# Final linear stage: interleaving the output scaling with the fp8 rounding rounds on the Vector engine

A Trainium2 kernel in raw Bass, reviewed for correctness before it was run.

## The reference

~~~python
import numpy as np
import jax
import jax.numpy as jnp
def _softmax(x, axis=-1):
    return jax.nn.softmax(x, axis=axis)
def _gelu(x):
    return jax.nn.gelu(x, approximate=True)
def _silu(x):
    return jax.nn.silu(x)
def _sigmoid(x):
    return jax.nn.sigmoid(x)
def _layernorm(x, axis=-1, eps=1e-05):
    m = jnp.mean(x, axis=axis, keepdims=True)
    v = jnp.var(x, axis=axis, keepdims=True)
    return (x - m) / jnp.sqrt(v + eps)
def _scatter_add(tgt, idx, src, axis=0):
    return tgt.at[idx].add(src)
def _segment_sum(src, seg, n):
    return jax.ops.segment_sum(src, seg, n)
kernel_name = 'mk_flamingo_gated_d2_seqx_r4_421506'
def setup_inputs(seed: int=0):
    np.random.seed(seed)
    _w = jnp.asarray
    def _rec_inputs():
        import jax
        import jax.numpy as jnp
        _rk = jax.random.key(seed)
        x = -0.0002928 + 1 * jax.random.normal(jax.random.fold_in(_rk, 1), (16, 128, 256), jnp.float32)
        _lenS = 128 - jax.random.randint(jax.random.fold_in(_rk, 7), (16,), 0, max(1, 128 // 4) + 1, jnp.int32)
        _lenS2 = 128 - jax.random.randint(jax.random.fold_in(_rk, 8), (16,), 0, max(1, 128 // 4) + 1, jnp.int32)
        _ctx_1024P = jax.random.normal(jax.random.fold_in(_rk, 11), (16, 16, 256), jnp.float32)
        _ctx_1024c = jax.random.dirichlet(jax.random.fold_in(_rk, 511), 0.3 * jnp.ones((16,), jnp.float32), (16, 128))
        _ctx_1024t = jnp.einsum('bsk,bkd->bsd', _ctx_1024c, _ctx_1024P)
        _ctx_1024t = _ctx_1024t * jax.lax.rsqrt(jnp.mean(jnp.square(_ctx_1024t)) + 1e-12) * 0.953939
        ctx_1024 = -1.39393e-06 + 0.999914 * (_ctx_1024t + 0.3 * jax.random.normal(jax.random.fold_in(_rk, 611), (16, 128, 256), jnp.float32))
        itok_BxSx2_0_63 = jax.random.randint(jax.random.fold_in(_rk, 12), (16, 128, 2), 0, 64, jnp.int32)
        _g = jax.random.normal(jax.random.fold_in(_rk, 9001), (2, 2), jnp.float32)
        _g = jnp.sign(_g) * jnp.maximum(jnp.abs(_g), 1.0) + (_g == 0) * 1.0
        g_xattn = _g[0]
        g_ffn = _g[1]
        return (x, ctx_1024, itok_BxSx2_0_63, g_xattn, g_ffn)
    x, ctx_1024, itok_BxSx2_0_63, g_xattn, g_ffn = _rec_inputs()
    def _L0_xattn_setup():
        import jax, jax.numpy as jnp
        import numpy as np
        ROPE_BASE = 100.0
        def _rope1d(tok, pos1d, base=ROPE_BASE):
            d = tok.shape[-1]
            inv_freq = 1.0 / base ** (jnp.arange(0, d, 2, dtype=jnp.float32) / d)
            ang = pos1d.astype(jnp.float32)[..., None] * inv_freq
            ang = jnp.concatenate([ang, ang], axis=-1)
            cos = jnp.cos(ang)[:, None]
            sin = jnp.sin(ang)[:, None]
            x1, x2 = jnp.split(tok, 2, axis=-1)
            rot = jnp.concatenate([-x2, x1], axis=-1)
            return tok * cos + rot * sin
        def _rope2d(tok, pos):
            ty, tx = jnp.split(tok, 2, axis=-1)
            ty = _rope1d(ty, pos[..., 0])
            tx = _rope1d(tx, pos[..., 1])
            return jnp.concatenate([ty, tx], axis=-1)
        key = jax.random.key(seed)
        ks = jax.random.split(key, 16)
        B, Nq, Nk, dim, H = (2, 512, 512, 256, 16)
        s = dim ** (-0.5)
        inp = {'query': jax.random.normal(ks[0], (B, Nq, dim), jnp.float32), 'key': jax.random.normal(ks[1], (B, Nk, dim), jnp.float32), 'value': jax.random.normal(ks[2], (B, Nk, dim), jnp.float32), 'Wq': jax.random.normal(ks[3], (dim, dim), jnp.float32) * s, 'bq': jnp.zeros((dim,), jnp.float32), 'Wk': jax.random.normal(ks[4], (dim, dim), jnp.float32) * s, 'bk': jnp.zeros((dim,), jnp.float32), 'Wv': jax.random.normal(ks[5], (dim, dim), jnp.float32) * s, 'bv': jnp.zeros((dim,), jnp.float32), 'Wp': jax.random.normal(ks[6], (dim, dim), jnp.float32) * s, 'bp': jnp.zeros((dim,), jnp.float32), 'qpos': jax.random.randint(ks[7], (B, Nq, 2), 0, 64, jnp.int64 if jax.config.jax_enable_x64 else jnp.int32), 'kpos': jax.random.randint(ks[8], (B, Nk, 2), 0, 64, jnp.int64 if jax.config.jax_enable_x64 else jnp.int32), 'num_cls': 1}
        return inp
    _L0_xattn_all = _L0_xattn_setup()
    _L0_xattn_in = {k: v for k, v in _L0_xattn_all.items() if k in ('Wq', 'bq', 'Wk', 'bk', 'Wv', 'bv', 'Wp', 'bp')}
    del _L0_xattn_all
    def _L0_ffn_setup():
        import jax, jax.numpy as jnp
        import numpy as np
        B, T, C, I, E = (4, 512, 256, 704, 7)
        def _swiglu(h, w1, w2, w3):
            return jax.nn.silu(h @ w1.T) * (h @ w3.T) @ w2.T
        key = jax.random.key(seed)
        ks = jax.random.split(key, 9)
        sc_c = 1.0 / np.sqrt(C)
        sc_i = 1.0 / np.sqrt(I)
        return {'x': jax.random.normal(ks[0], (B, T, C), jnp.float32), 'router_w': jax.random.normal(ks[1], (E, C), jnp.float32) * sc_c, 'routing_bias': jnp.zeros((E,), jnp.float32), 'sw1': jax.random.normal(ks[2], (I, C), jnp.float32) * sc_c, 'sw2': jax.random.normal(ks[3], (C, I), jnp.float32) * sc_i, 'sw3': jax.random.normal(ks[4], (I, C), jnp.float32) * sc_c, 'ew1': jax.random.normal(ks[5], (E, I, C), jnp.float32) * sc_c, 'ew2': jax.random.normal(ks[6], (E, C, I), jnp.float32) * sc_i, 'ew3': jax.random.normal(ks[7], (E, I, C), jnp.float32) * sc_c}
    _L0_ffn_all = _L0_ffn_setup()
    _L0_ffn_in = {k: v for k, v in _L0_ffn_all.items() if k in ('router_w', 'routing_bias', 'sw1', 'sw2', 'sw3', 'ew1', 'ew2', 'ew3')}
    del _L0_ffn_all
    def _L1_xattn_setup():
        import jax, jax.numpy as jnp
        import numpy as np
        EPS = 1e-05
        def layer_norm(x, g, b):
            mu = jnp.mean(x, axis=-1, keepdims=True)
            var = jnp.var(x, axis=-1, keepdims=True)
            return (x - mu) * jax.lax.rsqrt(var + EPS) * g + b
        key = jax.random.key(seed)
        ks = jax.random.split(key, 8)
        dim, heads, dim_head = (256, 16, 64)
        inner = heads * dim_head
        b, n, m = (8, 1024, 64)
        s = dim ** (-0.5)
        return {'x': jax.random.normal(ks[0], (b, n, dim), jnp.float32), 'latents': jax.random.normal(ks[1], (b, m, dim), jnp.float32), 'ln_m_g': jnp.ones((dim,), jnp.float32), 'ln_m_b': jnp.zeros((dim,), jnp.float32), 'ln_l_g': jnp.ones((dim,), jnp.float32), 'ln_l_b': jnp.zeros((dim,), jnp.float32), 'Wq': jax.random.normal(ks[2], (dim, inner), jnp.float32) * s, 'Wkv': jax.random.normal(ks[3], (dim, 2 * inner), jnp.float32) * s, 'Wout': jax.random.normal(ks[4], (inner, dim), jnp.float32) * s}
    _L1_xattn_all = _L1_xattn_setup()
    _L1_xattn_in = {k: v for k, v in _L1_xattn_all.items() if k in ('ln_m_g', 'ln_m_b', 'ln_l_g', 'ln_l_b', 'Wq', 'Wkv', 'Wout')}
    del _L1_xattn_all
    def _L1_ffn_setup():
        import jax, jax.numpy as jnp
        import numpy as np
        FP8_MAX = 448.0
        def quant_fp8(x):
            amax = jnp.max(jnp.abs(x)).astype(jnp.float32)
            scale = jnp.minimum(FP8_MAX / jnp.maximum(amax, 1e-12), FP8_MAX)
            x_fp8 = jnp.clip(x * scale, -FP8_MAX, FP8_MAX).astype(jnp.float8_e4m3fn)
            return (x_fp8, 1.0 / scale)
        key = jax.random.key(seed)
        k1, k2, k3 = jax.random.split(key, 3)
        B, S, IN, OUT = (4, 2048, 256, 256)
        input = jax.random.normal(k1, (B, S, IN), dtype=jnp.float32)
        bound = 1.0 / np.sqrt(IN)
        weight = jax.random.uniform(k2, (OUT, IN), dtype=jnp.float32, minval=-bound, maxval=bound)
        bias = jax.random.uniform(k3, (OUT,), dtype=jnp.float32, minval=-bound, maxval=bound)
        return {'input': input, 'weight': weight, 'bias': bias}
    _L1_ffn_all = _L1_ffn_setup()
    _L1_ffn_in = {k: v for k, v in _L1_ffn_all.items() if k in ('weight', 'bias')}
    del _L1_ffn_all
    return {'x': x, 'ctx_1024': ctx_1024, 'itok_BxSx2_0_63': itok_BxSx2_0_63, 'g_xattn': g_xattn, 'g_ffn': g_ffn, 'L0_xattn_Wq': _L0_xattn_in['Wq'], 'L0_xattn_bq': _L0_xattn_in['bq'], 'L0_xattn_Wk': _L0_xattn_in['Wk'], 'L0_xattn_bk': _L0_xattn_in['bk'], 'L0_xattn_Wv': _L0_xattn_in['Wv'], 'L0_xattn_bv': _L0_xattn_in['bv'], 'L0_xattn_Wp': _L0_xattn_in['Wp'], 'L0_xattn_bp': _L0_xattn_in['bp'], 'L0_ffn_router_w': _L0_ffn_in['router_w'], 'L0_ffn_routing_bias': _L0_ffn_in['routing_bias'], 'L0_ffn_sw1': _L0_ffn_in['sw1'], 'L0_ffn_sw2': _L0_ffn_in['sw2'], 'L0_ffn_sw3': _L0_ffn_in['sw3'], 'L0_ffn_ew1': _L0_ffn_in['ew1'], 'L0_ffn_ew2': _L0_ffn_in['ew2'], 'L0_ffn_ew3': _L0_ffn_in['ew3'], 'L1_xattn_ln_m_g': _L1_xattn_in['ln_m_g'], 'L1_xattn_ln_m_b': _L1_xattn_in['ln_m_b'], 'L1_xattn_ln_l_g': _L1_xattn_in['ln_l_g'], 'L1_xattn_ln_l_b': _L1_xattn_in['ln_l_b'], 'L1_xattn_Wq': _L1_xattn_in['Wq'], 'L1_xattn_Wkv': _L1_xattn_in['Wkv'], 'L1_xattn_Wout': _L1_xattn_in['Wout'], 'L1_ffn_weight': _L1_ffn_in['weight'], 'L1_ffn_bias': _L1_ffn_in['bias']}
def reference(x, ctx_1024, itok_BxSx2_0_63, g_xattn, g_ffn, L0_xattn_Wq, L0_xattn_bq, L0_xattn_Wk, L0_xattn_bk, L0_xattn_Wv, L0_xattn_bv, L0_xattn_Wp, L0_xattn_bp, L0_ffn_router_w, L0_ffn_routing_bias, L0_ffn_sw1, L0_ffn_sw2, L0_ffn_sw3, L0_ffn_ew1, L0_ffn_ew2, L0_ffn_ew3, L1_xattn_ln_m_g, L1_xattn_ln_m_b, L1_xattn_ln_l_g, L1_xattn_ln_l_b, L1_xattn_Wq, L1_xattn_Wkv, L1_xattn_Wout, L1_ffn_weight, L1_ffn_bias):
    import jax
    import jax.numpy as jnp
    def _L0_xattn_ref(query, key, value, Wq, bq, Wk, bk, Wv, bv, Wp, bp, qpos, kpos, num_cls):
        import jax, jax.numpy as jnp
        import numpy as np
        ROPE_BASE = 100.0
        def _rope1d(tok, pos1d, base=ROPE_BASE):
            d = tok.shape[-1]
            inv_freq = 1.0 / base ** (jnp.arange(0, d, 2, dtype=jnp.float32) / d)
            ang = pos1d.astype(jnp.float32)[..., None] * inv_freq
            ang = jnp.concatenate([ang, ang], axis=-1)
            cos = jnp.cos(ang)[:, None]
            sin = jnp.sin(ang)[:, None]
            x1, x2 = jnp.split(tok, 2, axis=-1)
            rot = jnp.concatenate([-x2, x1], axis=-1)
            return tok * cos + rot * sin
        def _rope2d(tok, pos):
            ty, tx = jnp.split(tok, 2, axis=-1)
            ty = _rope1d(ty, pos[..., 0])
            tx = _rope1d(tx, pos[..., 1])
            return jnp.concatenate([ty, tx], axis=-1)
        B, Nq, C = query.shape
        Nk = key.shape[1]
        H = 16
        Dh = C // H
        scale = Dh ** (-0.5)
        nc = int(num_cls)
        def split_heads(x, W, b, N):
            return (x @ W.T + b).reshape(B, N, H, Dh).transpose(0, 2, 1, 3)
        q = split_heads(query, Wq, bq, Nq)
        k = split_heads(key, Wk, bk, Nk)
        v = split_heads(value, Wv, bv, Nk)
        q_nc = _rope2d(q[:, :, nc:], qpos[:, nc:])
        k_nc = _rope2d(k[:, :, nc:], kpos[:, nc:])
        sim_rope = jnp.einsum('bhqd,bhkd->bhqk', q_nc, k_nc)
        if nc > 0:
            sim_qcls_k = jnp.einsum('bhqd,bhkd->bhqk', q[:, :, :nc], k[:, :, nc:])
            sim_q = jnp.einsum('bhqd,bhkd->bhqk', q, k[:, :, :nc])
            sim = jnp.concatenate([sim_qcls_k, sim_rope], axis=-2)
            sim = jnp.concatenate([sim_q, sim], axis=-1)
        else:
            sim = sim_rope
        attn = jax.nn.softmax(sim * scale, axis=-1)
        x = jnp.einsum('bhqk,bhkd->bhqd', attn, v)
        x = x.transpose(0, 2, 1, 3).reshape(B, Nq, C)
        return x @ Wp.T + bp
    def _L0_ffn_ref(x, router_w, routing_bias, sw1, sw2, sw3, ew1, ew2, ew3):
        import jax, jax.numpy as jnp
        import numpy as np
        B, T, C, I, E = (4, 512, 256, 704, 7)
        def _swiglu(h, w1, w2, w3):
            return jax.nn.silu(h @ w1.T) * (h @ w3.T) @ w2.T
        b, t, c = x.shape
        shared_out = _swiglu(x, sw1, sw2, sw3)
        logits = jnp.clip(x @ router_w.T + routing_bias, -50.0, 50.0)
        probs = jax.nn.sigmoid(logits)
        num_switched = 1
        topk_probs, topk_idx = jax.lax.top_k(probs, num_switched)
        topk_probs = jnp.clip(topk_probs, 1e-08, 1.0 - 1e-08)
        xf = x.reshape(-1, c)
        sel = topk_idx.reshape(-1)
        p = topk_probs.reshape(-1)
        switched = jnp.zeros_like(xf)
        n_experts = ew1.shape[0]
        for e in range(n_experts):
            y = _swiglu(xf, ew1[e], ew2[e], ew3[e])
            w = jnp.where(sel == e, p, 0.0)
            switched = switched + w[:, None] * y
        switched = switched.reshape(b, t, c)
        total_weight = 0.5 + topk_probs.sum(axis=-1)
        total_weight = jnp.clip(total_weight[..., None] + 1e-08, 0.5, 2.0)
        return 0.5 / total_weight * shared_out + switched / total_weight
    def _L1_xattn_ref(x, latents, ln_m_g, ln_m_b, ln_l_g, ln_l_b, Wq, Wkv, Wout):
        import jax, jax.numpy as jnp
        import numpy as np
        EPS = 1e-05
        def layer_norm(x, g, b):
            mu = jnp.mean(x, axis=-1, keepdims=True)
            var = jnp.var(x, axis=-1, keepdims=True)
            return (x - mu) * jax.lax.rsqrt(var + EPS) * g + b
        heads, dim_head = (16, 64)
        scale = dim_head ** (-0.5)
        x = layer_norm(x, ln_m_g, ln_m_b)
        lat = layer_norm(latents, ln_l_g, ln_l_b)
        b, m, _ = lat.shape
        q = lat @ Wq
        kv_input = jnp.concatenate([x, lat], axis=1)
        kv = kv_input @ Wkv
        k, v = jnp.split(kv, 2, axis=-1)
        def split_heads(t):
            return t.reshape(t.shape[0], t.shape[1], heads, dim_head).transpose(0, 2, 1, 3)
        q, k, v = (split_heads(q), split_heads(k), split_heads(v))
        dots = jnp.einsum('bhid,bhjd->bhij', q, k) * scale
        attn = jax.nn.softmax(dots, axis=-1)
        out = jnp.einsum('bhij,bhjd->bhid', attn, v)
        out = out.transpose(0, 2, 1, 3).reshape(b, m, heads * dim_head)
        return out @ Wout
    def _L1_ffn_ref(input, weight, bias):
        import jax, jax.numpy as jnp
        import numpy as np
        FP8_MAX = 448.0
        def quant_fp8(x):
            amax = jnp.max(jnp.abs(x)).astype(jnp.float32)
            scale = jnp.minimum(FP8_MAX / jnp.maximum(amax, 1e-12), FP8_MAX)
            x_fp8 = jnp.clip(x * scale, -FP8_MAX, FP8_MAX).astype(jnp.float8_e4m3fn)
            return (x_fp8, 1.0 / scale)
        prev_shape = input.shape
        x2d = input.reshape(-1, weight.shape[1])
        w_fp8, w_scale = quant_fp8(weight)
        x_fp8, x_scale = quant_fp8(x2d)
        acc = jnp.matmul(x_fp8.astype(jnp.float32), w_fp8.astype(jnp.float32).T)
        out2d = (acc * (x_scale * w_scale) + bias).astype(jnp.bfloat16)
        out = out2d.reshape(*prev_shape[:-1], weight.shape[0]).astype(input.dtype)
        return out
    x = x + jnp.tanh(g_xattn[0]) * _L0_xattn_ref(_layernorm(x, axis=-1), ctx_1024, ctx_1024, L0_xattn_Wq, L0_xattn_bq, L0_xattn_Wk, L0_xattn_bk, L0_xattn_Wv, L0_xattn_bv, L0_xattn_Wp, L0_xattn_bp, itok_BxSx2_0_63, itok_BxSx2_0_63, 1)
    x = x + jnp.tanh(g_ffn[0]) * _L0_ffn_ref(_layernorm(x, axis=-1), L0_ffn_router_w, L0_ffn_routing_bias, L0_ffn_sw1, L0_ffn_sw2, L0_ffn_sw3, L0_ffn_ew1, L0_ffn_ew2, L0_ffn_ew3)
    x = x + jnp.tanh(g_xattn[1]) * _L1_xattn_ref(ctx_1024, _layernorm(x, axis=-1), L1_xattn_ln_m_g, L1_xattn_ln_m_b, L1_xattn_ln_l_g, L1_xattn_ln_l_b, L1_xattn_Wq, L1_xattn_Wkv, L1_xattn_Wout)
    x = x + jnp.tanh(g_ffn[1]) * _L1_ffn_ref(_layernorm(x, axis=-1), L1_ffn_weight, L1_ffn_bias)
    return x
_drawn_inputs = setup_inputs
def setup_inputs(seed=0):
    import zlib
    import numpy as np
    out = dict(_drawn_inputs(seed))
    spreads = {'g_ffn': (-1.0, 0.59),
     'L0_xattn_bq': (0.0, 0.1),
     'L0_xattn_bk': (0.0, 0.353),
     'L0_xattn_bv': (0.0, 0.1),
     'L0_xattn_bp': (0.0, 0.1),
     'L0_ffn_routing_bias': (0.0, 0.1),
     'L1_xattn_ln_m_g': (1.0, 0.2),
     'L1_xattn_ln_m_b': (0.0, 0.1),
     'L1_xattn_ln_l_g': (1.0, 0.2),
     'L1_xattn_ln_l_b': (0.0, 0.1)}
    factors = {}
    for name, (base, spread) in spreads.items():
        noise = np.random.default_rng([zlib.crc32(name.encode()), seed]).standard_normal(out[name].shape)
        drawn = base * np.exp(spread * noise) if base else spread * noise
        out[name] = jnp.asarray(drawn.astype(out[name].dtype))
    for name, factor in factors.items():
        out[name] = (out[name] * factor).astype(out[name].dtype)
    return out
~~~

## The kernel before

This version passed the check below.

Parts that the change does not touch are left out, as marked.

~~~python
from contextlib import ExitStack
import numpy as np
import concourse.bass as bass
from concourse import mybir
F32 = mybir.dt.float32
BF16 = mybir.dt.bfloat16
I32 = mybir.dt.int32
U32 = mybir.dt.uint32
ALU = mybir.AluOpType
ACT = mybir.ActivationFunctionType
AX = mybir.AxisListType
P = 128
NB = 16
D = 256
KT = D // P
EPS = 1e-5
H0, DH0 = 16, 16
SLOT = 64
KSTACK = 3 * DH0
ROPE_BASE = 100.0
NFREQ = DH0 // 4
ANGLE_STEPS = 11 + NFREQ
NE = 7
FF = 704
FT = -(-FF // P)
FLAST = FF - (FT - 1) * P
W1, W3, W2 = 0, KT * FF, 2 * KT * FF
WCOLS = W2 + FT * D
QC = WCOLS // 4
NTOK = NB * P
NT = (NTOK + NE * (P - 1)) // P
CH = 512
NCH = NTOK // CH
H1, DH1 = 16, 64
SIGMOID_ONE = 25 * float(np.log(2))
# ... lines 36 to 50 left out
def stage_rope_attention(nc, T, C, tag="A"):
    xres = C["xres"]
    with ExitStack() as ctx:
        def sb(name, shape, dt=F32):
            return ctx.enter_context(nc.sbuf_tensor(tag + name, shape, dt))
        def ps(name, shape, dt=F32):
            return ctx.enter_context(nc.psum_tensor(tag + name, shape, dt))
        def sem(name):
            return nc.alloc_semaphore(name=tag + name)
# ... lines 60 to 73 left out
        E = sb("E", [P, H0, P])
        PT = sb("PT", [P, H0, P])
# ... lines 76 to 78 left out
        OT = sb("OT", [P, KT, P])
# ... lines 80 to 149 left out
        def halves(ap):
            return ap.rearrange("p h (a s f) -> p h a s f", a=2, s=2)
        def table(tab, b, half=None):
            if half is None:
                t = tab[:, bass.ds(b, 1), :, :, :].rearrange("p o a s f -> p o (a s f)")
# ... lines 155 to 157 left out
        with nc.Block() as block:
# ... lines 159 to 179 left out
            def _(pool):
# ... lines 181 to 183 left out
                pool.wait_ge(C["s_tanh"], 1)
                pool.tensor_scalar(bias[:, 3, :], bias[:, 3, :], tg[:, 0:1], None, ALU.mult).then_inc(s_bpg, 1)
                pool.wait_ge(s_bpg, 1)
                stats_gpsimd(pool)
                pool.wait_ge(s_tabs, 3)
                def rope_k(b, u):
# ... lines 190 to 193 left out
                    for s in range(2):
                        pool.tensor_tensor(halves(krot[:])[:, :, :, s, :], halves(kb)[:, :, :, 1 - s, :],
                                           table(sinT, b, s), ALU.mult).then_inc(s_krot, 1)
                    pool.tensor_scalar(k3[:, :, DH0:2 * DH0], kb, first[:], None, ALU.mult).then_inc(s_k3, 1)
                    pool.tensor_scalar(k3[:, :, 2 * DH0:3 * DH0], kb, rest[:], None, ALU.mult).then_inc(s_k3, 1)
                    pool.wait_ge(s_kcos, b + 1)
                    pool.wait_ge(s_krot, 2 * b + 2)
# ... lines 201 to 208 left out
            def _(act):
                act.wait_ge(s_tab, ANGLE_STEPS)
                act.activation(sc[:, 0], red[:, 0], ACT.Sin).then_inc(s_sin, 1)
                act.activation(sc[:, 1], red[:, 2], ACT.Sin).then_inc(s_sin, 1)
                def begin(b, u):
                    act.wait_ge(s_xTp, b + 1)
                    wait(act, s_qp, b - 1)
                    act.activation(xnT[:, u], pT[0][:, 0:KT], ACT.Copy).then_inc(s_xT, 1)
                def turn(b, u, which):
                    wait(act, s_S, 4 * b - 4)
                    dst, first_bank, src, done = {"q": (qT, 0, s_qTp, s_qT), "k": (kT, 2, s_kTp, s_kT)}[which]
                    for h in range(2):
                        act.wait_ge(src, 2 * b + h + 1)
                        act.activation(dst[:, u, 4 * h:4 * h + 4], pS[first_bank + h][:], ACT.Copy).then_inc(done, 1)
                def exp(b, j):
                    act.wait_ge(s_sub, 4 * b + j + 1)
                    act.activation(E[:, 4 * j:4 * j + 4], E[:, 4 * j:4 * j + 4], ACT.Exp,
                                   scale=DH0 ** -0.5).then_inc(s_E, 1)
                def evac(b, j):
                    act.wait_ge(s_PTp, 4 * b + j + 1)
# ... lines 229 to 257 left out
            def _(pe):
# ... lines 259 to 289 left out
                def turn(b, u, which):
                    src, first_bank, ready, done = {"q": (q3, 0, s_q3, s_qTp), "k": (k3, 2, s_k3, s_kTp)}[which]
                    pe.wait_ge(ready, 3 * (b + 1))
                    wait(pe, s_sub, 4 * b - 2 + first_bank)
                    for h in range(2):
                        for n in range(4):
                            mm = pe.transpose(pS[first_bank + h][:, n],
                                              src[:, 8 * h + 2 * n:8 * h + 2 * n + 2].rearrange("p h d -> p (h d)"),
                                              ident[:])
                        mm.then_inc(done, 1)
                def weigh(b, u, begun):
                    for j in range(4):
# ... lines 302 to 304 left out
                        elif j == 1:
                            pe.wait_ge(s_xT, begun)
                        else:
                            pe.wait_ge(s_PT, 4 * b + j - 1)
                        for n in range(4):
# ... lines 310 to 350 left out
            def _(dve):
# ... lines 352 to 358 left out
                for f in range(NFREQ):
                    inv = np.float32(1.0) / np.float32(ROPE_BASE) ** np.float32(2 * f / (DH0 // 2))
                    ins = dve.tensor_scalar(ang[:, :, :, f], posf[:], float(inv), None, ALU.mult)
                    n_tab[0] += 1
                    ins.then_inc(s_tab, 1)
                dve.wait_ge(s_tab, n_tab[0])
                MAGIC = 1.5 * 2.0 ** 23
                TWO_PI = 2 * np.pi
# ... lines 367 to 370 left out
                link(dve.tensor_scalar(turns[:], ang[:], float(1 / TWO_PI), MAGIC, ALU.mult, ALU.add))
                link(dve.tensor_scalar(turns[:], turns[:], -MAGIC, None, ALU.add))
                for c in (c1, c2, c3):
                    link(dve.scalar_tensor_tensor(ang[:], turns[:], -c, ang[:], ALU.mult, ALU.add))
                PI = float(np.nextafter(np.float32(np.pi), np.float32(0)))
                link(dve.tensor_scalar(red[:, 0], ang[:], PI, -PI, ALU.min, ALU.max))
                link(dve.tensor_scalar(red[:, 2], ang[:], float(np.pi / 2), None, ALU.add))
                link(dve.tensor_scalar(red[:, 1], red[:, 2], float(np.pi), -TWO_PI, ALU.is_gt, ALU.mult))
                link(dve.tensor_tensor(red[:, 2], red[:, 2], red[:, 1], ALU.add))
# ... lines 380 to 383 left out
                for s in range(2):
                    ins = dve.tensor_scalar(cosT[:, :, :, s, :], sc[:, 1], rest[:], None, ALU.mult)
                    link(ins)
                    ins = dve.tensor_scalar(sinT[:, :, :, s, :], sc[:, 0], rest[:], -1.0 if s == 0 else 1.0,
                                            ALU.mult, ALU.mult)
                    link(ins)
# ... lines 390 to 404 left out
                def rope_q(b, u):
# ... lines 406 to 419 left out
                    for s in range(2):
                        dve.tensor_tensor(halves(qrot[:])[:, :, :, s, :], halves(qb)[:, :, :, 1 - s, :],
                                          table(sinT, b, s), ALU.mult).then_inc(s_qrot, 1)
                    dve.tensor_scalar(q3[:, :, 2 * DH0:3 * DH0], qb, first[:], None, ALU.mult).then_inc(s_q3, 1)
                    dve.wait_ge(s_qcos, b + 1)
                    dve.wait_ge(s_qrot, 2 * b + 2)
# ... lines 426 to 434 left out
                def finish(b):
# ... lines 436 to 447 left out
                    dve.bn_stats(stats[:], xw[:]).then_inc(s_bs, 1)
                    dve.tensor_scalar(x, xw[:], 0.0, None, ALU.add).then_inc(s_keep, 1)
                    dve.wait_ge(s_bs, b + 1)
                    dve.tensor_scalar(bstats[:, bass.ds(b, 1), :].rearrange("p o n -> p (o n)"), stats[:], 0.0, None,
                                      ALU.add).then_inc(s_keep, 1)
                def first_(b, u):
                    norm(0, 0)
                    rope_q(0, 0)
                    norm(1, 1)
                def step(b, u):
                    shift(b - 1)
                    rope_q(b, u)
                    if isinstance(b, int) and b == 1:
                        dve.wait_ge(s_cx, 16)
                    dve.bn_stats(ctx_stats[:, bass.ds(b, 1), :].rearrange("p o n -> p (o n)"), row(cx, b)).then_inc(s_cst, 1)
                    if ahead(b, NB):
                        norm(b + 1, 1 - u)
                    finish(b - 1)
                def last(b, u):
                    shift(b - 1)
                    dve.bn_stats(ctx_stats[:, 0], cx[:, 0]).then_inc(s_cst, 1)
                    dve.wait_ge(s_cst, NB)
                    for j in range(NB):
                        dve.bn_aggr(C["ctx_mv"][:, j], ctx_stats[:, j]).then_inc(s_cmv, 1)
                    finish(b - 1)
                rotate(dve, NB, first_, step, last)
def norm_stats(nc, C, tag):
    def sem(name):
        return nc.alloc_semaphore(name=tag + name)
    mv, rstd, half, vare, bstats = (C[k] for k in ("mv", "rstd", "half", "vare", "bstats"))
    s_mv, s_ve, s_rstd = sem("mean_var"), sem("var_eps"), sem("rstd_ready")
    def vector(dve):
        for b in range(NB):
            dve.bn_aggr(mv[:, b], bstats[:, b]).then_inc(s_mv, 1)
    def gpsimd(pool):
        pool.wait_ge(s_mv, NB)
        pool.tensor_scalar(vare[:], mv[:, :, 1], EPS, None, ALU.add).then_inc(s_ve, 1)
        pool.wait_ge(s_ve, 1)
        pool.tensor_tensor(rstd[:], vare[:], half[:], ALU.pow).then_inc(s_rstd, 1)
    return vector, gpsimd, s_rstd
FP8_MAX = 448.0
FP8_SCALE_STEPS = 4
FP8_STEPS = 4
def fp8_scale(dve, sc, greatest, steps):
    for i, make in enumerate((
            lambda: dve.tensor_scalar(sc[:, 1:2], greatest[:], 1e-12, None, ALU.max),
            lambda: dve.reciprocal(sc[:, 1:2], sc[:, 1:2]),
            lambda: dve.tensor_scalar(sc[:, 0:1], sc[:, 1:2], FP8_MAX, FP8_MAX, ALU.mult, ALU.min),
            lambda: dve.reciprocal(sc[:, 1:2], sc[:, 0:1]))):
        make().then_inc(steps, 1)
        dve.wait_ge(steps, i + 1)
def to_fp8(dve, dst, src, sc, place, steps, n, done):
    z, s = place
    dve.tensor_scalar(z, src, sc[:, 0:1], FP8_MAX, ALU.mult, ALU.min).then_inc(steps, 1)
    dve.wait_ge(steps, n + 1)
    dve.tensor_scalar(s.bitcast(U32), z.bitcast(U32), 0x7F800000, None, ALU.bitwise_and).then_inc(steps, 1)
    dve.wait_ge(steps, n + 2)
    dve.tensor_scalar(s, s, 2.0 ** -6, 1.5 * 2.0 ** 20, ALU.max, ALU.mult).then_inc(steps, 1)
    dve.wait_ge(steps, n + 3)
    dve.scalar_tensor_tensor(z, z, -FP8_MAX, s, ALU.max, ALU.add).then_inc(steps, 1)
    dve.wait_ge(steps, n + 4)
    dve.tensor_tensor(dst, z, s, ALU.subtract).then_inc(done, 1)
def row(ap, b):
    return ap[:, bass.ds(b, 1), :].rearrange("p o n -> p (o n)")
def stage_experts(nc, T, C, tag="B"):
    xres, ident, mv, rstd, tg = (C[k] for k in ("xres", "ident", "mv", "rstd", "tg"))
    with ExitStack() as ctx:
        def sb(name, shape, dt=F32):
            return ctx.enter_context(nc.sbuf_tensor(tag + name, shape, dt))
        def sem(name):
            return nc.alloc_semaphore(name=tag + name)
        we = sb("we", [P, 2, NE * WCOLS], BF16)
        ws = C["wide"][:, 0:2 * WCOLS].rearrange("p (a n) -> p a n", a=2)
        xT2 = C["wide"][:, 2 * WCOLS:2 * (WCOLS + KT * NTOK)].rearrange("p (a k t) -> p a k t", a=2, k=KT)
        stage = sb("stage", [P, 2, QC])
        cvar = sb("cvar", [P, NB])
        am = sb("am", [P, 1])
        amr = sb("amr", [P, 1])
        rw = sb("rw", [P, KT, NE])
        rb = sb("rb", [P, NE])
        spare = we[:, 0, (NE - 2) * WCOLS:(NE - 2) * WCOLS + 2 * NB * D].bitcast(F32).rearrange(
            "p (b n) -> p b n", n=D)
        lg = sb("lg", [P, NB, NE])
        key = sb("key", [P, NB, NE])
        pr = sb("pr", [P, NB, NE])
        one = sb("one", [P, NB, NE])
        run = sb("run", [P, NB + 1, NE])
        tmp = sb("tmp", [P, NB, NE])
        pos = sb("pos", [P, NB])
        posi = C["slot_of"]
        r16 = sb("r16", [P, NB])
        p16 = sb("p16", [P, NB])
        cshare = sb("cshare", [P, NB])
        croute = C["croute"]
        cnt = sb("cnt", [P, NE])
        cnti = sb("cnti", [P, NE], I32)
        ends = sb("ends", [P, NE + 1])
        pref_i = sb("pref_i", [P, NE], I32)
        pref = sb("pref", [P, NE])
        slot_i = sb("slot_i", [1, NT], I32)
        slot_f = sb("slot_f", [1, NT])
        past = sb("past", [1, NT, NE])
        eidf = sb("eidf", [1, NT])
        eid = sb("eid", [1, NT], I32)
        bank = [ctx.enter_context(nc.psum_tensor(f"{tag}bank{i}", [P, 512], F32)) for i in range(8)]
# ... lines 553 to 601 left out
        s_amr = sem("linear_weights_greatest_of_all")
        s_q = sem("linear_rounding_steps")
        s_wq = sem("linear_weights_rounded")
        stats_vector, stats_gpsimd, s_rstd = norm_stats(nc, C, tag)
        with nc.Block() as block, ExitStack() as rctx:
            below = rctx.enter_context(nc.sbuf_tensor(tag + "below", [P, P], F32))
            ones = rctx.enter_context(nc.sbuf_tensor(tag + "ones", [P, P], F32))
            xw = rctx.enter_context(nc.sbuf_tensor(tag + "xw", [P, 2, D], F32))
            xT = rctx.enter_context(nc.sbuf_tensor(tag + "xT", [P, 2, KT, P], F32))
# ... lines 611 to 621 left out
            def _(pool):
# ... lines 623 to 635 left out
                low(1)
                pool.tensor_scalar(cvar[:], C["ctx_mv"][:, :, 1], EPS, None, ALU.add).then_inc(s_cve, 1)
                pool.wait_ge(s_cve, 1)
                pool.tensor_tensor(C["ctx_rstd"][:], cvar[:], C["half"][:], ALU.pow).then_inc(s_crs, 1)
# ... lines 640 to 644 left out
            def _(act):
# ... lines 646 to 655 left out
                high(1)
                rotate(act, NB, evac, evac, lambda j, u: None)
                act.wait_ge(s_key, 1)
                act.activation(pr[:], pr[:], ACT.Exp, scale=-1.0).then_inc(s_ex, 1)
                high(2)
                high(3)
            @block.tensor
            def _(pe):
# ... lines 664 to 676 left out
                def step(j, u):
                    turn(j, u)
                    logits(j - 1, 1 - u)
                rotate(pe, NB, turn, step, lambda j, u: logits(j - 1, 1 - u))
                pe.wait_ge(s_k2, 1)
                pe.wait_ge(s_one, 1)
# ... lines 683 to 686 left out
            def _(dve):
# ... lines 688 to 707 left out
                def step(j, u):
                    norm(j, u)
                    low(j - 1, 1 - u)
                rotate(dve, NB, norm, step, lambda j, u: low(j - 1, 1 - u))
                dve.wait_ge(s_lgp, NB)
                dve.tensor_tensor(lg[:], bank[2][:, 0:NB * NE].rearrange("p (b e) -> p b e", b=NB),
# ... lines 714 to 726 left out
                dve.wait_ge(s_one, 1)
                link(dve.tensor_scalar(pr[:], pr[:], 1.0, None, ALU.add))
                link(dve.reciprocal(pr[:], pr[:]))
                link(dve.tensor_tensor(tmp[:], pr[:], one[:], ALU.mult))
# ... lines 731 to 736 left out
                link(dve.tensor_tensor(croute[:], r16[:], p16[:], ALU.mult))
                link(dve.tensor_scalar(croute[:], croute[:], tg[:, 2:3], None, ALU.mult))
                link(dve.memset(run[:, 0], 0.0))
                link(dve.memset(ends[:, 0:1], 0.0))
                dve.wait_ge(s_cum, 1)
                total = bank[5][:, 0:NB * NE].rearrange("p (b e) -> p b e", b=NB)
                for b in range(NB):
                    link(dve.tensor_tensor(run[:, b + 1], run[:, b], total[:, b], ALU.add))
                link(dve.tensor_scalar(cnti[:], run[:, NB], float(P - 1), None, ALU.add))
                link(dve.tensor_scalar(cnti[:], cnti[:], P.bit_length() - 1, None, ALU.logical_shift_right))
                link(dve.tensor_copy(cnt[:], cnti[:]))
                for e in range(NE):
                    link(dve.tensor_tensor(ends[:, e + 1:e + 2], ends[:, e:e + 1], cnt[:, e:e + 1], ALU.add))
                link(dve.tensor_scalar(cnt[:], ends[:, 0:NE], float(P), None, ALU.mult))
                early = bank[4][:, 0:NB * NE].rearrange("p (b e) -> p b e", b=NB)
                link(dve.tensor_tensor(tmp[:], run[:, 0:NB], early, ALU.add))
# ... lines 753 to 759 left out
                link(dve.tensor_reduce(eidf[:], past[:], AX.X, ALU.add))
                link(dve.tensor_scalar(eid[:], eidf[:], float(NE - 1), None, ALU.min))
        act_s = sb("act_s", [P, 2, CH])
        hid = sb("hid", [P, FT * P])
        h2 = sb("h2", [P, 2, 2, FT * P], BF16)
        ysb = sb("ysb", [P, 2, D])
        QLATE = 4 * (NE - 2)
        def quarters(c, m):
            extra = 2
            if isinstance(c, int) and c == 0:
                return (2 * m, 2 * m + 1) if m < extra else (m + extra,)
            if isinstance(c, int) and c == NCH - 1:
                q0 = FT * c + extra
                return (q0 + 2 * m, q0 + 2 * m + 1) if m < extra else (q0 + m + extra,)
            return (c * FT + (m + extra),)
        assert 4 * NE == NCH * FT + 4 and FT % 2 == 0 and FT * (NCH - 1) + 2 <= QLATE
        def quarter(part, q):
            return we[:, part, bass.ds(q * QC, QC)]
        with nc.Block() as block:
# ... lines 779 to 789 left out
            def _(pool):
                pool.wait_ge(C["s_zeroed"], 16 * NT)
                for j in range(NB):
                    pool.indirect_dma_start(
                        out=C["slots"].rearrange("t p n -> (t p) n"),
                        out_offset=bass.IndirectOffsetOnAxis(ap=posi[:, j:j + 1].bitcast(U32), axis=0),
                        in_=spare[:, j], in_offset=None).then_inc(s_scat, 16)
                pool.wait_ge(s_scat, 16 * NB)
                pool.memset(hid[:, FF:FT * P], 0.0).then_inc(s_pad, 1)
                for u in range(2):
                    pool.memset(ysb[:, u], 0.0).then_inc(s_yst[u], 16)
            def m_rows(m):
                return P if m < FT - 1 else FLAST
            def before(n, m):
                return n if m == 0 else n - 1
            def rounds(eng, body):
                body(0)
# ... lines 807 to 829 left out
            def _(pe):
                def hidden(c, m):
                    n, u, rows = c * FT + m, m % 2, m_rows(m)
                    for which, base, done in ((0, W1, s_h1), (1, W3, s_h3)):
# ... lines 834 to 838 left out
                        for k in range(KT):
                            cols = slice(base + k * FF + m * P, base + k * FF + (m + 1) * P)
                            for a, b in ((0, 0), (0, 1), (1, 0)):
                                mm = pe.matmul(bank[2 * which + u][:], ws[:, a, cols],
                                               xT2[:, b, k, bass.ds(c * CH, CH)], start=(i == 0), stop=(i == 5))
                                i += 1
                        mm.then_inc(done, 1)
                def result(c, m):
                    n, u, rows = c * FT + m, m % 2, m_rows(m)
# ... lines 848 to 891 left out
        HT_BANKS = ((0, 4 * P), (1, (FT - 4) * P))
        with nc.Block() as block:
# ... lines 894 to 913 left out
            HH = FF // 2
# ... lines 915 to 955 left out
            def _(pe):
# ... lines 957 to 965 left out
                def hidden(t, u):
                    e = expert(t)
                    pe.wait_ge(s_tl, t + 1)
                    for base, b0, done in ((W1, 1, s_e1), (W3, 3, s_e3)):
# ... lines 970 to 973 left out
                        for i in range(2):
                            for k in range(KT):
                                for a, b in ((0, 0), (0, 1), (1, 0)):
                                    mm = pe.matmul(bank[b0 + i][:, 0:HH], xh[:, u, b, k],
                                                   we[:, a, bass.ds(e * WCOLS + (base + k * FF + i * HH), HH)],
                                                   start=(k + a + b == 0), stop=(k == KT - 1 and a == 1))
                        mm.then_inc(done, 1)
                def turn_hidden(t, u):
                    pe.wait_ge(s_ed, t + 1)
# ... lines 983 to 1047 left out
def stage_resampler(nc, T, C, tag="C"):
    xres, ident, mv, rstd, tg, half = (C[k] for k in ("xres", "ident", "mv", "rstd", "tg", "half"))
    with ExitStack() as ctx:
        def sb(name, shape, dt=F32):
            return ctx.enter_context(nc.sbuf_tensor(tag + name, shape, dt))
        def sem(name):
            return nc.alloc_semaphore(name=tag + name)
        NK = 2 * P
        INNER = H1 * DH1
        G = 4
# ... lines 1058 to 1079 left out
        E = sb("E", [P, 2, 4, NK])
        PT = sb("PT", [P, 2, 4, 2, P])
# ... lines 1082 to 1084 left out
        OT = sb("OT", [P, 2, INNER // P, P], BF16)
        pS = [ctx.enter_context(nc.psum_tensor(f"{tag}pS{i}", [P, 4, NK], F32)) for i in range(2)]
        pF = ctx.enter_context(nc.psum_tensor(f"{tag}pF", [P, 512], F32))
        pT = [ctx.enter_context(nc.psum_tensor(f"{tag}pT{i}", [P, 4, P], F32)) for i in range(2)]
        pO = ctx.enter_context(nc.psum_tensor(f"{tag}pO", [P, 512], F32))
# ... lines 1090 to 1135 left out
        GC = 4
# ... lines 1137 to 1142 left out
        with nc.Block() as block:
# ... lines 1144 to 1158 left out
            def _(act):
# ... lines 1160 to 1166 left out
                def q(b, u, i):
                    act.wait_ge(s_qp, 2 * b + i + 1)
                    act.activation(qT[:, u, 4 * i:4 * i + 4].rearrange("p m t -> p (m t)"), pF[:], ACT.Copy
                                   ).then_inc(s_q, 1)
                def k(b, u, i):
                    act.wait_ge(s_kp, 4 * b + i + 1)
                    act.activation(kT[:, u, 2 * i:2 * i + 2].rearrange("p m t -> p (m t)"), pF[:], ACT.Copy
                                   ).then_inc(s_k, 1)
                def exp(b, u, g):
                    act.wait_ge(s_sub, 4 * b + g + 1)
                    act.activation(E[:, g % 2], E[:, g % 2], ACT.Exp, scale=DH1 ** -0.5).then_inc(s_E, 1)
                def turned(b, u, g):
                    if g >= 2:
# ... lines 1180 to 1225 left out
            def _(pe):
                pe.wait_ge(s_one, 1)
                def turn(b, u, i):
# ... lines 1229 to 1234 left out
                    mm.then_inc(s_Tp, 1)
                def product(out, lhs, rhs, done=None):
                    i = 0
                    for k in range(KT):
# ... lines 1239 to 1242 left out
                def q(b, u, i):
# ... lines 1244 to 1247 left out
                    else:
                        pe.wait_ge(s_q, 2 * b + 1)
                    for m in range(4 * i, 4 * i + 4):
                        mm = product(pF[:, m % 4 * P:(m % 4 + 1) * P], lambda a, k: wq[:, a, k, m * P:(m + 1) * P],
                                     lambda c, k: kv2[:, u, c, k, P:NK])
                    mm.then_inc(s_qp, 1)
                def k_(b, u, i):
                    if isinstance(b, int) and b == 0:
                        pe.wait_ge(s_lo, 2)
                    if i == 0:
                        pe.wait_ge(s_q, 2 * b + 2)
                    else:
                        pe.wait_ge(s_k, 4 * b + i)
                    for m in range(2 * i, 2 * i + 2):
                        mm = product(pF[:, m % 2 * NK:(m % 2 + 1) * NK],
                                     lambda a, k: wk[:, a, k, m * P:(m + 1) * P], lambda c, k: kv2[:, u, c, k])
                    mm.then_inc(s_kp, 1)
                def v(b, u, i):
                    if isinstance(b, int) and b == 0:
                        pe.wait_ge(s_lo, 3)
                    if i == 0:
                        pe.wait_ge(s_k, 4 * b + 4)
                        wait(pe, s_OTl, 2 * b - 1)
                    else:
                        pe.wait_ge(s_v, 4 * b + i)
                    t, h = i // 2, i % 2
                    product(pF[:], lambda a, k: kv2[:, u, a, k, t * P:(t + 1) * P],
                            lambda c, k: wv[:, c, k, h * 512:(h + 1) * 512]).then_inc(s_vp, 1)
                def scores(b, u, g):
                    if g == 0:
                        pe.wait_ge(s_q, 2 * b + 2)
                        pe.wait_ge(s_k, 4 * b + 4)
                    if g >= 2:
# ... lines 1281 to 1299 left out
                def weigh(b, u, g):
                    pe.wait_ge(s_PT, 8 * b + 2 * g + 2)
                    if g == 0:
                        pe.wait_ge(s_v, 4 * b + 4)
                        wait(pe, s_x, b)
                    else:
                        pe.wait_ge(s_On, 4 * b + g)
                    for r in range(2):
# ... lines 1308 to 1336 left out
            def _(dve):
# ... lines 1338 to 1351 left out
                def norm(b, u, i):
                    for src, ap, means, scales in ((0, cx, mvctx, rctx), (1, xres, mv, rlat)):
                        m = means[:, bass.ds(b, 1), 0:1].rearrange("p o n -> p (o n)")
                        dve.tensor_scalar(xc[:, src], row(ap, b), m, scales[:, bass.ds(b, 1)],
                                          ALU.subtract, ALU.mult).then_inc(s_xc, 1)
                def scale(b, u, i):
                    dve.wait_ge(s_Tp, b + 1)
                    wait(dve, s_kvh, b)
                    wait(dve, s_kvl, b)
                    for src in range(2):
                        for k in range(KT):
                            dve.tensor_scalar(kvf[:, k, src * P:(src + 1) * P],
                                              pF[:, (2 * k + src) * P:(2 * k + src + 1) * P],
                                              gb[:, src, 0, k:k + 1], gb[:, src, 1, k:k + 1],
                                              ALU.mult, ALU.add).then_inc(s_aff, 1)
                    dve.wait_ge(s_kvh, b + 1)
# ... lines 1368 to 1380 left out
                def shift(b, u, g):
                    dve.wait_ge(s_S, 4 * b + g + 1)
                    if g >= 2:
                        dve.wait_ge(s_sub, 4 * b + g - 1)
                    else:
                        wait(dve, s_x, b)
                    dve.tensor_reduce(mx[:, g % 2], pS[g % 2][:], AX.X, ALU.max).then_inc(s_mx, 1)
# ... lines 1388 to 1392 left out
                def o_norm(b, u, g):
                    dve.wait_ge(s_O, 4 * b + g + 1)
                    if g >= 1:
                        dve.wait_ge(s_On, 4 * b + g)
                    else:
                        wait(dve, s_x, b)
                    if g % 2 == 0:
                        wait(dve, s_OTp, 2 * b + g // 2 - 1 if g else 2 * b)
                    dve.reciprocal(rs[:], psO[:, :, DH1]).then_inc(s_rs, 1)
                    dve.wait_ge(s_rs, 4 * b + g + 1)
# ... lines 1403 to 1420 left out
                def add(b, u, i):
# ... lines 1422 to 1430 left out
                    dve.wait_ge(s_bs, b + 1)
                    dve.tensor_scalar(row(xres, b), xw[:], 0.0, None, ALU.add).then_inc(s_keep, 1)
                    dve.bn_aggr(mv1[:], stats[:]).then_inc(s_mv1, 1)
                    if not isinstance(b, int) or b >= 1:
# ... lines 1435 to 1441 left out
                norm(0, 0, 0)
                interleaved(dve, {"T": scale, "norm": norm_next, "v": v},
                            {"exp": shift, "PV": o_norm, "OT": o_low, "y": add})
                norm_new(NB - 1)
                dve.wait_ge(s_xr, NB)
                greatest(NB - 1)
ORDER = [("F", "T", 0), ("A", "S", 0), ("A", "S", 1), ("F", "q", 0), ("A", "exp", 0), ("F", "q", 1),
# ... lines 1449 to 1453 left out
def stage_linear(nc, T, C, out, tag="D"):
    xres, tg, ident, rows, wq = (C[k] for k in ("xres", "tg", "ident", "rows", "linear_wq"))
    with ExitStack() as ctx:
        def sb(name, shape, dt=F32):
            return ctx.enter_context(nc.sbuf_tensor(tag + name, shape, dt))
        def sem(name):
            return nc.alloc_semaphore(name=tag + name)
        GB = 2
        bias = sb("bias", [P, D])
        xq = sb("xq", [P, NB, D], BF16)
        place = sb("place", [P, 2, 2, GB * D])
        am = sb("am", [P, 1])
        amr = sb("amr", [P, 1])
        sc = sb("sc", [P, 2])
        back = sb("back", [P, 1])
        idb = sb("idb", [P, P], BF16)
# ... lines 1470 to 1474 left out
        pT = [ctx.enter_context(nc.psum_tensor(f"{tag}pT{i}", [P, KT, P], BF16)) for i in range(2)]
        pY = [ctx.enter_context(nc.psum_tensor(f"{tag}pY{i}", [P, 512], F32)) for i in range(2)]
        s_in = sem("bias_in")
        s_id = sem("identity")
        s_am = sem("greatest_of_partition")
        s_amr = sem("greatest")
        s_c = sem("scale_steps")
        s_back = sem("output_scale")
        s_q = sem("rounding_steps")
        s_xq = sem("x_rounded")
        s_Tp = sem("xT_in_psum")
        s_T = sem("xT")
# ... lines 1487 to 1492 left out
        with nc.Block() as block:
            @block.sync
            def _(sp):
                sp.dma_start(bias[:], T["D_bias"].partition_broadcast(P)).then_inc(s_in, 16)
                for b in range(NB):
                    sp.wait_ge(s_fin, b + 1)
# ... lines 1499 to 1513 left out
            def _(act):
                def gate(b):
                    u = b % 2
                    act.wait_ge(s_yf, b + 1)
                    act.activation(yb[:, u], yf[:, u], ACT.Copy).then_inc(s_yb, 1)
                    act.wait_ge(s_yb, b + 1)
                    if b >= 2:
                        act.wait_ge(s_fin, b - 1)
                    act.activation(yg[:, u], yb[:, u], ACT.Copy, scale=tg[:, 3:4]).then_inc(s_yg, 1)
                for b in range(NB):
                    u = b % 2
                    act.wait_ge(s_Tp, b + 1)
                    if b >= 2:
                        act.wait_ge(s_y, b - 1)
                    act.activation(xT[:, u], pT[u][:], ACT.Copy).then_inc(s_T, 1)
                    if b >= 1:
                        gate(b - 1)
                gate(NB - 1)
            @block.tensor
            def _(pe):
                pe.wait_ge(s_id, 1)
                def turn(b):
                    u = b % 2
                    pe.wait_ge(s_xq, b // GB + 1)
                    if b >= 2:
                        pe.wait_ge(s_T, b - 1)
                    for k in range(KT):
                        mm = pe.transpose(pT[u][:, k], xq[:, b, k * P:(k + 1) * P], idb[:])
                    mm.then_inc(s_Tp, 1)
                turn(0)
                for b in range(NB):
                    u = b % 2
                    if b + 1 < NB:
                        turn(b + 1)
                    pe.wait_ge(s_T, b + 1)
                    if b >= 2:
                        pe.wait_ge(s_yf, b - 1)
                    for k in range(KT):
                        mm = pe.matmul(pY[u][:, 0:D], xT[:, u, k], wq[:, k], start=(k == 0), stop=(k == KT - 1))
                    mm.then_inc(s_y, 1)
            @block.vector
            def _(dve):
                dve.tensor_reduce(am[:], C["greatest"][:], AX.X, ALU.max).then_inc(s_am, 1)
                dve.wait_ge(s_amr, 1)
                fp8_scale(dve, sc, amr, s_c)
                dve.tensor_tensor(back[:], sc[:, 1:2], C["linear_sc"][:, 1:2], ALU.mult).then_inc(s_back, 1)
                def scale(b):
                    u = b % 2
                    dve.wait_ge(s_y, b + 1)
                    if b >= 2:
                        dve.wait_ge(s_yb, b - 1)
                    dve.scalar_tensor_tensor(yf[:, u], pY[u][:, 0:D], back[:], bias[:], ALU.mult,
                                             ALU.add).then_inc(s_yf, 1)
                for r in range(NB // GB):
                    if r >= 2:
                        dve.wait_ge(s_xq, r - 1)
                    cols = slice(GB * r, GB * (r + 1))
                    to_fp8(dve, xq[:, cols].rearrange("p b n -> p (b n)"), rows[:, cols].rearrange("p b n -> p (b n)"),
                           sc, (place[:, r % 2, 0], place[:, r % 2, 1]), s_q, FP8_STEPS * r, s_xq)
                    if r == 1:
                        dve.wait_ge(s_in, 16)
                        dve.wait_ge(s_back, 1)
                    if r >= 1:
                        for b in range(GB * (r - 1), GB * r):
                            scale(b)
                for b in range(NB - GB, NB):
                    scale(b)
def build(nc, T, out):
    with ExitStack() as ctx:
        def sb(name, shape, dt=F32):
            return ctx.enter_context(nc.sbuf_tensor(name, shape, dt))
        def sem(name):
            return ctx.enter_context(nc.semaphore(name))
        C = {}
        C["xres"] = xres = sb("xres", [P, NB, D])
        C["ident"] = ident = sb("ident", [P, P])
        C["first"] = first = sb("first", [P, 1])
        C["rest"] = rest = sb("rest", [P, 1])
        C["mv"] = mv = sb("mv", [P, NB, 2])
        C["rstd"] = rstd = sb("rstd", [P, NB])
        C["tg"] = tg = sb("tg", [P, 4])
        C["half"] = half = sb("half", [P, NB])
        C["vare"] = vare = sb("vare", [P, NB])
        C["bstats"] = stats0 = sb("bstats", [P, NB, 6])
        C["s_ident"] = s_ident = sem("ident_ready")
        C["s_masks"] = s_masks = sem("masks_ready")
        C["s_tanh"] = s_tanh = sem("tanh_ready")
        C["ctx_mv"] = sb("ctx_mv", [P, NB, 2])
        C["ctx_rstd"] = sb("ctx_rstd", [P, NB])
        C["pos"] = sb("pos", [P, NB, 2], I32)
        C["zero"] = sb("zero", [P, D])
        C["eps"] = sb("eps", [P, 1])
        C["wide"] = sb("wide", [P, 2 * max(WCOLS + KT * NTOK, 4 * KT * H1 * DH1)], BF16)
        C["slot_of"] = sb("slot_of", [P, NB], I32)
        C["croute"] = sb("croute", [P, NB])
        C["linear_w"] = sb("linear_w", [P, KT, D])
        C["linear_wq"] = sb("linear_wq", [P, KT, D], BF16)
        C["linear_sc"] = sb("linear_sc", [P, 2])
        C["s_pos"] = sem("pos_in")
        C["s_zero"] = sem("zeros_made")
        C["s_zeroed"] = sem("slots_zeroed")
        C["s_wide"] = sem("resampler_weights_in")
        C["slots"] = nc.dram_tensor(
            "slots", (NT, P, D), F32, kind="Internal").ap()
        C["results"] = nc.dram_tensor("results", (NT, P, D), F32, kind="Internal").ap()
        C["s_x"] = s_x = [sem(f"x_in{q}") for q in range(4)]
        s_g = sem("gates_in")
        s_m = sem("setup_memsets")
        with nc.Block() as block:
            @block.sync
            def _(sp):
# ... lines 1625 to 1656 left out
def kernel(**inputs):
# ... lines 1658 to 1696 left out
    T = {n: nc.dram_tensor(f"in_{n}", v.shape, mybir.dt.from_np(v.dtype), kind="ExternalInput").ap()
         for n, v in arrays.items()}
    out = nc.dram_tensor("out", (P, NB, D), F32, kind="ExternalOutput").ap()
# ... lines 1700 to 1703 left out
~~~

## The change

Each fp8 rounding round in `to_fp8` is a chain of dependent Vector instructions with a semaphore wait after each link, so the engine idles between links. The change adds a `between` callback to `to_fp8`, called after the first and second links. `stage_linear` uses it to issue the output scaling of already multiplied blocks in those gaps. Round r now scales blocks 2r-3 and 2r-2, the last three blocks are scaled after the loop, and the one-time waits for the bias and output scale move into `scale(0)`.

~~~diff
--- before.py
+++ after.py
@@ -495,13 +495,15 @@
             lambda: dve.tensor_scalar(sc[:, 0:1], sc[:, 1:2], FP8_MAX, FP8_MAX, ALU.mult, ALU.min),
             lambda: dve.reciprocal(sc[:, 1:2], sc[:, 0:1]))):
         make().then_inc(steps, 1)
         dve.wait_ge(steps, i + 1)
-def to_fp8(dve, dst, src, sc, place, steps, n, done):
+def to_fp8(dve, dst, src, sc, place, steps, n, done, between=lambda i: None):
     z, s = place
     dve.tensor_scalar(z, src, sc[:, 0:1], FP8_MAX, ALU.mult, ALU.min).then_inc(steps, 1)
+    between(0)
     dve.wait_ge(steps, n + 1)
     dve.tensor_scalar(s.bitcast(U32), z.bitcast(U32), 0x7F800000, None, ALU.bitwise_and).then_inc(steps, 1)
+    between(1)
     dve.wait_ge(steps, n + 2)
     dve.tensor_scalar(s, s, 2.0 ** -6, 1.5 * 2.0 ** 20, ALU.max, ALU.mult).then_inc(steps, 1)
     dve.wait_ge(steps, n + 3)
     dve.scalar_tensor_tensor(z, z, -FP8_MAX, s, ALU.max, ALU.add).then_inc(steps, 1)
@@ -1558,8 +1560,11 @@
                 fp8_scale(dve, sc, amr, s_c)
                 dve.tensor_tensor(back[:], sc[:, 1:2], C["linear_sc"][:, 1:2], ALU.mult).then_inc(s_back, 1)
                 def scale(b):
                     u = b % 2
+                    if b == 0:
+                        dve.wait_ge(s_in, 16)
+                        dve.wait_ge(s_back, 1)
                     dve.wait_ge(s_y, b + 1)
                     if b >= 2:
                         dve.wait_ge(s_yb, b - 1)
                     dve.scalar_tensor_tensor(yf[:, u], pY[u][:, 0:D], back[:], bias[:], ALU.mult,
@@ -1568,16 +1573,11 @@
                     if r >= 2:
                         dve.wait_ge(s_xq, r - 1)
                     cols = slice(GB * r, GB * (r + 1))
                     to_fp8(dve, xq[:, cols].rearrange("p b n -> p (b n)"), rows[:, cols].rearrange("p b n -> p (b n)"),
-                           sc, (place[:, r % 2, 0], place[:, r % 2, 1]), s_q, FP8_STEPS * r, s_xq)
-                    if r == 1:
-                        dve.wait_ge(s_in, 16)
-                        dve.wait_ge(s_back, 1)
-                    if r >= 1:
-                        for b in range(GB * (r - 1), GB * r):
-                            scale(b)
-                for b in range(NB - GB, NB):
+                           sc, (place[:, r % 2, 0], place[:, r % 2, 1]), s_q, FP8_STEPS * r, s_xq,
+                           between=lambda i: scale(GB * r - 3 + i) if GB * r - 3 + i >= 0 else None)
+                for b in range(NB - 3, NB):
                     scale(b)
 def build(nc, T, out):
     with ExitStack() as ctx:
         def sb(name, shape, dt=F32):
~~~

## The check

The check is the build for the chip, then a run in the instruction-level simulator with its race detector on. The run must end, and the outputs must be finite and agree with the reference within bounds. The ways it can end:

A. it passes
B. a data race: two accesses to the same memory (SBUF, PSUM or DRAM) that nothing orders, a PSUM bank conflict among them
C. a semaphore race: a wait that different increments can meet, or an increment or clear that is not ordered with a wait and can change what the wait sees
D. deadlock or hang: instructions wait on each other for ever, whether the build finds the cycle, the simulator stops, or the run times out
E. NaN or inf turns up in an output or on the way
F. wrong values: finite, but they differ from the reference by more than the check allows
G. a read of memory that was never written or still holds another tile's data, or an access out of bounds
H. the build refuses the kernel: no space, an operand or instruction that the hardware rules do not allow, or a check of the builder such as low-precision accumulation
I. the chip stops the program with an error

## The review, before the run

**Coverage of blocks.** GB is 2 and NB is 16, so r runs 0 to 7 and `between` gets i = 0 and 1. Round 0 gives -3 and -2, which the guard skips. Round 1 gives -1 (skipped) and 0. Round 2 gives 1 and 2, and so on to round 7 with 11 and 12. The tail `range(NB - 3, NB)` gives 13, 14, 15. Each block is scaled once and in ascending order, so `s_yf` still means "blocks 0..n-1 scaled". The lambda captures `r` but is called inside the same iteration.

**Deadlock, the main risk.** A scale now sits inside round r, before that round's `s_xq` increment, so it may rely only on `s_xq` = r.
- `scale(2r-3)` waits for `s_y` >= 2r-2. PE's trip 2r-3 first runs `turn(2r-2)`, which waits for `s_xq` >= (2r-2)//2+1 = r. Rounds 0..r-1 supply exactly r.
- `scale(2r-2)` waits for `s_y` >= 2r-1. PE's trip 2r-2 first runs `turn(2r-1)`, needing (2r-1)//2+1 = r. This is satisfied with no slack. Scaling block 2r-1 here would hang, because `turn(2r)` needs r+1.
- At r=1, `scale(0)` needs `turn(0)` and `turn(1)`, both satisfied by `s_xq` = 1.
- PE's matmul b waits for `s_yf` >= b-1. For b = 2r-2 that is 2r-3, reached once `scale(2r-4)` in the previous round is done.
- ACT reaches the copy of `xT` for block 2r-2 after `gate(2r-4)`, which needs `s_yf` >= 2r-3: also the previous round.
- `scale(b)` waits for `s_yb` >= b-1, that is `gate(b-2)`. For b = 2r-2 this is `gate(2r-4)`, already enabled.
- In the tail, `s_xq` reaches 8, enough for `turn(15)`. `scale(13)`, `scale(14)` and `scale(15)` then alternate with PE and ACT without needing more rounding.
- `gate` also waits for `s_fin`. Its producer is left out, but it is untouched and the order of blocks it follows is unchanged.

**Rounding chain.** The inserted instruction reads `pY`, `back` and `bias` and writes `yf`; it does not touch `z`, `s` or `xq`. Per the Trainium skill's VectorE page, program order alone does not make a same-engine read-after-write safe. Here `dve.wait_ge(steps, n + 1)` and `n + 2` remain before the dependent links. Scaling never increments `s_q`, so each round adds four and the base `FP8_STEPS * r` still fits.

**Reuse of `place`.** Round r still waits for `s_xq` >= r-1, so round r-2's last read of that half has completed.

**`yf` and `pY`.** `scale(b)` overwrites `yf[:, u]` only after `gate(b-2)` has read it, by `dve.wait_ge(s_yb, b - 1)`. The matmul into `pY[u]` waits for `s_yf` >= b-1, so block b-2 has been read. Each `pY` is 512 fp32 values, one full bank, so PE filling one while Vector reads the other avoids the bank collision described on the skill's PSUM page. `pT` ordering between PE and ACT is unchanged.

**`bias` and `back`.** The waits on `s_in` and `s_back` now precede the first scaling instruction in `scale(0)`. Block 0 is always first, so later scales inherit them. The bias DMA is SP's first instruction and waits on nothing here; `back` is issued earlier on the same engine.

**Other callers and numerics.** A `to_fp8` call without `between` gets the no-op default and emits the same instructions. Operands, shapes and dtypes are unchanged, so the build rules and the arithmetic are as before. No new uninitialised read appears.

The place that deserves least trust is the offset `GB * r - 3 + i`: it is the largest that does not wait on its own round. The numbers close it.

A 95%, B 1%, C 1%, D 2%, E 0%, F 0.5%, G 0%, H 0.5%, I 0%.

Forecast: A.

## The result

The version passed the check.

## An earlier try

An earlier version of this change deadlocked:

~~~text
DeadlockException: Deadlock detected!
simulate(): machine quiescent with 11 timeline(s) still parked — deadlock:
  core 0 I-8201: parked on SemWait { wait: SyncWait { sync_type: semaphore, id: 127, ant_name: Some("Dout_ready"), wait_mode: sem_ge_imm, wait_value: Some(2), wait_reg: None }, receive_overhead_ns: 0 }
  core 0 I-8240: parked on SemWait { wait: SyncWait { sync_type: semaphore, id: 126, ant_name: Some("Dy_gated"), wait_mode: sem_ge_imm, wait_value: Some(2), wait_reg: None }, receive_overhead_ns: 35 }
  core 0 I-8242: parked on DeviceAcquire { device: Engine { engine: Pool, component: WAIT_STAGE }, role: OTHER, parts: DeviceParts { mask: 65535, mode: 0 } }
  core 0 I-8294: parked on SemWait { wait: SyncWait { sync_type: semaphore, id: 121, ant_name: Some("DxT_in_psum"), wait_mode: sem_ge_imm, wait_value: Some(3), wait_reg: None }, receive_overhead_ns: 4 }
  core 0 I-8422: parked on SemWait { wait: SyncWait { sync_type: semaphore, id: 120, ant_name: Some("Dx_rounded"), wait_mode: sem_ge_imm, wait_value: Some(2), wait_reg: None }, receive_overhead_ns: 12 }
[cut]
~~~

From that version to this one:

~~~diff
--- before.py
+++ after.py
@@ -1569,20 +1569,20 @@
                         dve.wait_ge(s_yb, b - 1)
                     dve.scalar_tensor_tensor(yf[:, u], pY[u][:, 0:D], back[:], bias[:], ALU.mult,
                                              ALU.add).then_inc(s_yf, 1)
                 for r in range(NB // GB):
                     if r >= 2:
                         dve.wait_ge(s_xq, r - 1)
                     cols = slice(GB * r, GB * (r + 1))
                     to_fp8(dve, xq[:, cols].rearrange("p b n -> p (b n)"), rows[:, cols].rearrange("p b n -> p (b n)"),
                            sc, (place[:, r % 2, 0], place[:, r % 2, 1]), s_q, FP8_STEPS * r, s_xq,
-                           between=lambda i: scale(GB * (r - 1) + i) if r >= 1 else None)
-                for b in range(NB - GB, NB):
+                           between=lambda i: scale(GB * r - 3 + i) if GB * r - 3 + i >= 0 else None)
+                for b in range(NB - 3, NB):
                     scale(b)
 def build(nc, T, out):
     with ExitStack() as ctx:
         def sb(name, shape, dt=F32):
             return ctx.enter_context(nc.sbuf_tensor(name, shape, dt))
         def sem(name):
             return ctx.enter_context(nc.semaphore(name))
         C = {}
         C["xres"] = xres = sb("xres", [P, NB, D])
~~~

## Which parts matter

Each of these was run through the same check:

- the change without its part at lines 1562 to 1562 (from `dve.wait_ge(s_y, b + 1)`) of the kernel before: failed with a data race ("RaceCondition: Single-core race (core 0) / READ(Dbias) without proper synchronization with prior op WRITE(Dbias) that updates Dbias_in to 16, but this READ only waited on Dbias_in >= 0 since its last clear or decrement (336 increments before that are not counted). The prior op is SDMA packets on HWDGE queue of SP (qSPDynamicHW) engines 0,1,2,3,4,5,6,7,8,9,10,11,12,13,14,15 (#130 on engine 0). / Prior Instruction I-8197 :  SP DMACopy out=[dt.float32@Dbias_set:[[256, 128], [1, 256]]] in=[dt.float32@in_D_bias_set:[[0, 128], [1, 256]]] queue=qSPDynamicHW mod")
- the change without its part at lines 1572 to 1579 (from `sc, (place[:, r % 2, 0], place[:, r % 2, 1]), s_q, FP8_STEPS * r, s_xq`) of the kernel before: passed the check

## Why

**The rounding chain and PE.** On the Vector engine, round r now runs in this order: clamp link, `between(0)`, mask link, `between(1)`, then the remaining links. Only the last link, the subtract, increments `s_xq`. Anything issued from `between` therefore comes before its own round's `s_xq` increment and can count on at most r of them.

PE's trip b runs `turn(b + 1)`, if there is such a block, before the matmul that increments `s_y` to b + 1, and `turn` begins with `pe.wait_ge(s_xq, b // GB + 1)` for its own block. With `GB * r - 3 + i`, the later scale of round r takes block 2r-2. It needs `turn(2r-1)`, which waits for (2r-1)//2 + 1 = r. That is met with nothing to spare.

**The slip that broke it.** The earlier try used `scale(GB * (r - 1) + i)`, which is one block further on. In round 1 the second callback is `scale(1)`, which waits for `s_y` >= 2. On the Vector engine this waiter stands before round 1's subtract, which would raise `s_xq` to 2.

On PE, trip 1 puts `turn(2)` before matmul 1, and `turn(2)` waits for `s_xq` >= 2. So Vector waited for PE's matmul 1, while PE waited for a subtract that stood behind Vector's wait. The printed report agrees:
- One timeline is parked on `Dx_rounded` with `wait_value: Some(2)`. This matches `turn(2)`.
- One is parked on `DxT_in_psum` with 3. This matches ACT's copy for block 2, `act.wait_ge(s_Tp, b + 1)`.

The Vector engine's own entry is not among the lines printed, so its place comes from the code. The printed differences between that try and the passing version are the block offset with its guard and the length of the tail.

**Bias.** The old loop held the waits under `if r == 1`, and the change removes them there. The new waits in `scale` under `if b == 0` are the only order between the bias DMA and the first scale. With that part left out, the check failed on `READ(Dbias)`, which "only waited on Dbias_in >= 0". Block 0 is the first scale on an in-order engine, so one wait there covers the later ones. The same run also dropped the `s_back` wait, but its report names only the bias.

**`yf` and `pY`.** These waits are unchanged:
- `dve.wait_ge(s_yb, b - 1)` keeps `scale(b)` from overwriting a `yf` half that ACT has not read.
- `pe.wait_ge(s_yf, b - 1)` keeps PE off a `pY` that Vector has not read.

They stay correct because blocks are still scaled once each in ascending order: 0 to 12 in the rounds, then 13 to 15 from `range(NB - 3, NB)`. A missed or repeated block would have shifted the counts. Not run.

**The links themselves.** The inserted scale touches none of `z`, `s` or `xq` and does not increment `s_q`. The waits `n + 1` and `n + 2` still stand before the dependent links.

**The loop part.** Leaving out the loop edit, with the earlier waits in `scale` kept, also passed. The interleaving is therefore not needed for correctness.

**What is not settled.** No run shows whether the gaps are filled profitably. The producer of `s_fin` is left out above, as is any other caller of `to_fp8`; the passing run covers them only as a whole.

## On a chip

The pass leaves open whether the tight hand-over between Vector, PE and ACT behaves the same on a chip and whether it saves time; no chip run or timing is shown. The code orders every reuse of `pY` by semaphore, and the Trainium skill's PSUM page says that two engines accessing one bank and quadrant at the same time raise an error on the chip.

## The review in hindsight

The forecast was right. The deciding step was to treat a scale inside round r as able to rely only on r increments of `s_xq`, and then to carry PE's look-ahead through: "`turn(2r-1)`, needing (2r-1)//2+1 = r. This is satisfied with no slack."

The next sentence, "Scaling block 2r-1 here would hang, because `turn(2r)` needs r+1", describes the earlier try exactly. For r = 1 it gives `turn(2)` waiting for 2, which is the value parked on `Dx_rounded`. The least-trusted place it named, the offset `GB * r - 3 + i`, is in one of the two lines that differ between the deadlocked and the passing version; the other is the tail's range, which follows from it.

It also checked that the `s_in` wait precedes the first scaling instruction. The run with that part left out confirmed that this wait is what orders the bias read. It listed the two waits together without separating their weight, and the runs do not separate them either.

## What to carry to other kernels

When work is moved into the middle of a chain that ends in a semaphore increment, count what that work needs with the chain's own increment not yet given, and include any look-ahead the other engine performs first. Here one block too far ahead made a cycle, because PE turned the next block before multiplying the current one. When a one-time wait is moved along with the work, check that the new place comes before the first use: with the waits left out, the race detector reported the bias read.
